# A change to a kernel

A Trainium2 kernel in raw Bass. Each change is traced through the code before it is run; then its result is given, and at the end why.

## The inputs

From the reference program:

~~~python
kernel_name = 'mk_seq_preln_d1_jaxref_r8_75e587'
~~~

The reference program's inputs, by name, type and shape:

~~~text
L0_attn_hidden: float32 [4, 512, 256]
L0_attn_memory: float32 [256, 128]
L0_attn_Wq: float32 [1024, 256]
L0_attn_Wk: float32 [1024, 128]
L0_attn_Wv: float32 [1024, 128]
L0_attn_Wo: float32 [256, 1024]
L0_attn_log_beta: float32 [8]
L0_attn_g_state: float32 [256]
L0_attn_b_state: float32 [256]
L0_attn_g_mem: float32 [128]
L0_attn_b_mem: float32 [128]
L0_ffn_ln1_w: float32 [256]
L0_ffn_ln2_w: float32 [256]
L0_ffn_wq: float32 [256, 2048]
L0_ffn_wk: float32 [256, 2048]
L0_ffn_wv: float32 [256, 2048]
L0_ffn_wo: float32 [2048, 256]
L0_ffn_gate_w: float32 [16, 256]
L0_ffn_eg_w: float32 [16, 176, 256]
L0_ffn_eu_w: float32 [16, 176, 256]
L0_ffn_ed_w: float32 [16, 256, 176]
L0_ffn_sg_w: float32 [352, 256]
L0_ffn_su_w: float32 [352, 256]
L0_ffn_sd_w: float32 [256, 352]
~~~

## The kernel

This version passes the check below. Parts that the changes do not touch are left out, as marked.

~~~python
import concourse.bass as bass
from concourse import mybir
from contextlib import ExitStack
F32 = mybir.dt.float32
F32R = mybir.dt.float32r
BF16 = mybir.dt.bfloat16
I32 = mybir.dt.int32
ALU = mybir.AluOpType
ACT = mybir.ActivationFunctionType
AX = mybir.AxisListType
P = 128
B, S, D = 4, 512, 256
DC = D // P
TB = S // P
NT = B * TB
MH, MD, MN = 8, 128, 256
# ... lines 17 to 25 stand in the diff
ITEM = 2 * EI
CHUNKS = (P, P, ITEM - 2 * P)
NCH = len(CHUNKS)
ITEMS = 1 + E // 2
SPLIT = 4097.0
GUARD = 3e38
DVE_STEPS = 33
ROUTER_STEPS = 42
class Tally:
    def __init__(self, per_body=0, before=0):
        self.per_body, self.before, self.n = per_body, before, 0
    def more(self):
        self.n += 1
        return self.n
    def value(self, i, n):
        return i * self.per_body + (self.before + n) if self.per_body else self.before + n
    def check(self):
        assert self.n == self.per_body, (self.n, self.per_body)
def inverse_root(dve, y, arg, half, term, step_done, steps, i=0):
    dve.tensor_scalar(half.bitcast(I32), arg.bitcast(I32), 1, None, ALU.arith_shift_right).then_inc(step_done, 1)
    dve.wait_ge(step_done, steps.value(i, steps.more()))
    dve.tensor_scalar(y.bitcast(I32), half.bitcast(I32), -1.0, float(0x5F3759DF), ALU.mult, ALU.add).then_inc(step_done, 1)
    dve.wait_ge(step_done, steps.value(i, steps.more()))
    dve.tensor_scalar(half, arg, -0.5, None, ALU.mult).then_inc(step_done, 1)
    dve.wait_ge(step_done, steps.value(i, steps.more()))
    for _ in range(4):
# ... lines 52 to 57 left out
def setup(nc, io, ps, x_all, fold, stats, consts):
    ctx = ExitStack()
    with ctx:
        tile = lambda n, s, d=F32: ctx.enter_context(nc.sbuf_tensor(n, s, d))
        sem = lambda n: ctx.enter_context(nc.semaphore(n))
# ... lines 63 to 74 left out
        bn = tile("bn_setup", [P, NT + NC, 6])
# ... lines 76 to 78 left out
        ident, mask_bias, ident_bf, mask_bf = consts
        memory_in, small_in, kv_w_in, q_w_in, o_w_in = (sem(n) for n in ("memory_in", "small_in", "kv_w_in", "q_w_in", "o_w_in"))
        tokens_in = [sem(f"tokens_in{b}") for b in range(B)]
        const_step, stats_done, root_done, memory_done = (sem(n) for n in ("const_step", "stats_done", "root_done", "memory_done"))
# ... lines 83 to 85 left out
        block = ctx.enter_context(nc.Block())
        @block.sync
        def _(sp):
            sp.dma_start(memory[:, :, :], io["memory"].rearrange("(c p) d -> p c d", p=P)).then_inc(memory_in, 16)
            for dst, name in ((g_mem, "g_mem"), (b_mem, "b_mem")):
                sp.dma_start(dst[:, :], io[name].rearrange("(p a) -> p a", a=1)).then_inc(small_in, 16)
            sp.dma_start(half_beta[:, :], io["log_beta"].rearrange("(a h) -> a h", a=1).to_broadcast([P, MH])).then_inc(small_in, 16)
            sp.dma_start(stats["gains"][:, :, :], io["gains"]).then_inc(small_in, 16)
            sp.dma_start(wkT[:, :], io["wkT"]).then_inc(kv_w_in, 16)
            sp.dma_start(wvT[:, :], io["wvT"]).then_inc(kv_w_in, 16)
            sp.dma_start(wq[:, :, :], io["wq_m"].rearrange("(h p) d -> p h d", p=P)).then_inc(q_w_in, 16)
            sp.dma_start(woT[:, :, :], io["woT"].rearrange("(h p) d -> p h d", p=P)).then_inc(o_w_in, 16)
        @block.gpsimd
        def _(pool):
            pool.memset(ident[:, :], 0.0).then_inc(const_step, 1)
            pool.memset(mask_bias[:, :], 0.0).then_inc(const_step, 1)
            pool.wait_ge(const_step, 2)
            pool.affine_select(out=ident[:, :], in_=ident[:, :], compare_op=ALU.not_equal, fill=1.0,
                               base=0, pattern=[[-1, P]], channel_multiplier=1).then_inc(const_step, 1)
            pool.affine_select(out=mask_bias[:, :], in_=mask_bias[:, :], compare_op=ALU.is_ge, fill=-1e30,
                               base=0, pattern=[[-1, P]], channel_multiplier=1).then_inc(const_step, 1)
            pool.wait_ge(const_step, 4)
            pool.tensor_copy(ident_bf[:, :], ident[:, :]).then_inc(const_step, 1)
            pool.tensor_copy(mask_bf[:, :], mask_bias[:, :]).then_inc(const_step, 1)
        @block.scalar
        def _(act):
# ... lines 112 to 133 left out
        def _(dve):
# ... lines 135 to 149 left out
            dve.tensor_copy(stats["mean"][:, :], mv[:, 0:NT, 0])
# ... lines 151 to 166 left out
        def _(pe):
# ... lines 168 to 201 left out
def shared(nc, tile, sem):
    m = Shared()
    m.y = tile("y", [P, TB, D])
    m.tT = tile("tT", [P, DC, S])
    m.cwT = tile("cwT", [E, S])
# ... lines 207 to 216 stand in the diff
    m.scores_done, m.max_ready, m.exp_done = sem("scores_done"), sem("max_ready"), sem("exp_done")
    m.w_mid_ready = sem("w_mid_ready")
    m.w_hi_ready, m.w_lo_ready, m.hT_split = sem("w_hi_ready"), sem("w_lo_ready"), sem("hT_split")
    m.rinv_ready, m.prob_ready = sem("rinv_ready"), sem("prob_ready")
    m.pT_done, m.pT_act_saved, m.pT_dve_saved = sem("pT_done"), sem("pT_act_saved"), sem("pT_dve_saved")
    m.o_done, m.o_saved, m.ao_done = sem("o_done"), sem("o_saved"), sem("ao_done")
    m.gate_done, m.shifted_ready, m.e_ready = sem("gate_done"), sem("shifted_ready"), sem("e_ready")
    m.cw_ready, m.cwT_done, m.cwT_ready = sem("cw_ready"), sem("cwT_done"), sem("cwT_ready")
    m.wgu_in, m.wd_in, m.cwB_in = ([sem(f"{n}{e}") for e in range(2)] for n in ("wgu_in", "wd_in", "cwB_in"))
    m.gu_done, m.silu_done, m.weighted_ready, m.hidden_ready = sem("gu_done"), sem("silu_done"), sem("weighted_ready"), sem("hidden_ready")
    m.down_done, m.result_ready, m.out_stored = sem("down_done"), sem("result_ready"), sem("out_stored")
    return m
def credits(nc, m):
    with nc.Block() as block:
        @block.tensor
        def _(pe):
            pe.sem_inc(m.qkv_done, 6)
        @block.scalar
        def _(act):
            act.sem_inc(m.R_ready, 2)
            act.sem_inc(m.exp_done, TB)
            act.sem_inc(m.pT_act_saved, 1)
            act.sem_inc(m.o_saved, 2)
        @block.vector
        def _(dve):
            dve.sem_inc(m.v_saved, 1)
            dve.sem_inc(m.pT_dve_saved, 1)
            dve.sem_inc(m.hidden_ready, 2)
class Experts:
    def __init__(self, nc, ctx, m, ps, io, out, b, banks):
        tile = lambda n, s, d=F32: ctx.enter_context(nc.sbuf_tensor(n, s, d))
        self.m, self.ps, self.io, self.out, self.b = m, ps, io, out, b
        self.banks = banks
        self.lag = 1 if banks[0] == banks[1] else 2
        self.wgu = tile(f"wgu_{self.lag}", [P, 2, 2, DC, ITEM])
        self.wd = tile(f"wd_{self.lag}", [P, 2, NCH, D])
        self.cwB = tile(f"cwB_{self.lag}", [P, 2, NCH, S])
        self.act_g = tile(f"act_g_{self.lag}", [P, 2, S])
# ... lines 255 to 261 left out
    def load_d(self, sp, idx, e):
        rows = self.io["wd"][idx * 2 + e]
        sp.dma_start(self.wd[:, e, 0:2, :], rows[0:2 * P, :].rearrange("(c p) n -> p c n", p=P)).then_inc(self.m.wd_in[e], 16)
        sp.dma_start(self.wd[0:CHUNKS[2], e, 2, :], rows[2 * P:ITEM, :]).then_inc(self.m.wd_in[e], 16)
    def sync(self, sp, router):
# ... lines 267 to 274 left out
        def item(idx, e):
            n = lambda k: b * (ITEMS * NCH) + (idx * (2 * NCH) + (NCH * e + k))
            sp.wait_ge(m.gu_done, n(-NCH))
# ... lines 278 to 280 left out
        def weights(idx, e):
            sp.wait_ge(m.weighted_ready, b * (NCH * (ITEMS - 1)) + (idx * (2 * NCH) + NCH * (e - 2)))
# ... lines 283 to 291 left out
    def pool(self, pool):
        m, b = self.m, self.b
        with pool.Fori(0, (ITEMS - 1) // 2) as i:
            for e in (1, 0):
                pool.wait_ge(m.cwB_in[e], b * (64 * (ITEMS // 2)) + (i * 64 + 64))
                for c, rows in enumerate(CHUNKS):
                    k = NCH * (2 - e) + c
# ... lines 299 to 311 stand in the diff
        last.then_inc(m.gu_done, 1)
    def down(self, pe, n, c, e, idx, par, start=False, stop=False):
        m, b = self.m, self.b
        if c == 0:
            pe.wait_ge(m.wd_in[e], b * (32 * (5 - e)) + (idx * 32 + 32))
        pe.wait_ge(m.hidden_ready, b * (ITEMS * NCH) + (n + 3))
        rows = CHUNKS[c]
        for t in range(TB):
            last = pe.matmul(self.ps[4 + t // 2][:, (t % 2) * D:(t % 2 + 1) * D], self.hidden[0:rows, par, t * P:(t + 1) * P],
                             self.wd[0:rows, e, c, :], start=start and t % 2 == 0, stop=stop and t % 2 == 1)
        if stop:
            last.then_inc(m.down_done, 1)
    def silu(self, act, n, c, par):
        m, b, rows = self.m, self.b, CHUNKS[c]
        act.wait_ge(m.gu_done, b * (ITEMS * NCH) + (n + 1))
        act.activation(self.act_g[0:rows, par, :], self.ps[self.banks[par][0]][0:rows, :], ACT.Silu).then_inc(m.silu_done, 1)
    def hide(self, dve, n, c, par, routed):
        m, b, rows = self.m, self.b, CHUNKS[c]
        if routed:
            dve.wait_ge(m.weighted_ready, b * (NCH * (ITEMS - 1)) + (n - NCH + 1))
        else:
            dve.wait_ge(m.silu_done, b * (ITEMS * NCH) + (n + 1))
# ... lines 334 to 341 left out
class Router:
    def __init__(self, nc, ctx, m, ps, io, x_all, stats, hn, b, where):
        tile = lambda n, s, d=F32: ctx.enter_context(nc.sbuf_tensor(f"{n}_{where}", s, d))
        self.m, self.ps, self.io, self.b = m, ps, io, b
        self.x_all, self.stats, self.hn = x_all, stats, hn
        self.bn, self.mv = tile("bn_y", [P, TB, 6]), tile("mv_y", [P, TB, 2])
        self.arg, self.root, self.half, self.term = (tile(n, [P, TB]) for n in ("arg_y", "root_y", "half_y", "term_y"))
# ... lines 349 to 361 left out
        sp.nop(nofuse=True)
    def normalise_tokens(self, dve):
        m, b, bn, mv, arg, root = self.m, self.b, self.bn, self.mv, self.arg, self.root
# ... lines 365 to 369 left out
        dve.nop(nofuse=True)
# ... lines 371 to 408 left out
    def transpose(self, pe, ident):
        m, b = self.m, self.b
        pe.wait_ge(m.cw_ready, b + 1)
        for t in range(TB):
            last = pe.transpose(self.ps[3][0:E, t * P:(t + 1) * P], self.cw[:, t, :], ident[:, :])
        last.then_inc(m.cwT_done, 1)
# ... lines 415 to 425 left out
        dve.nop(nofuse=True)
# ... lines 427 to 430 left out
        dve.nop(nofuse=True)
# ... lines 432 to 456 left out
def experts_alone(nc, m, ps, io, out, x_all, stats, consts, b):
    with ExitStack() as ctx:
# ... lines 459 to 462 left out
        block = ctx.enter_context(nc.Block())
        PAIRS = (ITEMS - 1) // 2
        @block.sync
        def _(sp):
            x.sync(sp, router)
            sp.wait_ge(m.out_stored, 16 * B)
        @block.gpsimd
        def _(pool):
            x.pool(pool)
        @block.tensor
        def _(pe):
# ... lines 474 to 481 left out
            with pe.Fori(0, PAIRS) as i:
                for k in range(2 * NCH):
                    item, c = divmod(k, NCH)
                    x.gate_up(pe, i * (2 * NCH) + (NCH + k), c, 1 - item, i + item, (NCH + k) % 2)
                    before, c = divmod(k - 1, NCH)
# ... lines 487 to 489 left out
        def _(act):
            router.keep_tokens(act)
            for c in range(NCH):
                x.silu(act, c, c, c % 2)
                if c == 0:
                    router.exponentials(act)
            with act.Fori(0, PAIRS) as i:
                for k in range(2 * NCH):
                    x.silu(act, i * (2 * NCH) + (NCH + k), k % NCH, (NCH + k) % 2)
        @block.vector
        def _(dve):
# ... lines 501 to 508 left out
            with dve.Fori(0, PAIRS) as i:
                for k in range(2 * NCH):
                    x.hide(dve, i * (2 * NCH) + (NCH + k), k % NCH, (NCH + k) % 2, True)
            x.result(dve)
def memory_attention(nc, m, io, out, ps, x_all, fold, stats, consts, b, beside):
    PAIRS = ((0, 1), (2, 3))
    ctx = ExitStack()
    with ctx:
# ... lines 517 to 534 stand in the diff
        experts = Experts(nc, ctx, m, ps, io, out, b - 1, ((6, 7), (6, 7))) if beside else None
# ... lines 536 to 551 stand in the diff
                if s == 0:
                    pe.wait_ge(m.hT_ready, b * TB + (t + 1))
                else:
                    pe.wait_ge(m.wT_ready, b * (NS * 4) + (4 * nth(s - 1, t) + 4))
                for u in range(4 * half, 4 * half + 4):
                    bank, at = ps[score_bank(s, t, u)], (u % 2) * MN
                    if nth(s, t) == 0:
                        pass
                    elif u % 2 == 0 and nth(s, t) == 1:
                        pe.wait_ge(m.R_ready, b * (NS * 4) + (2 + u // 2 + 1))
                    elif u % 2 == 0:
                        pe.wait_ge(m.R_ready, b * (NS * 4) + (4 * nth(s, t) + u // 2 + 1))
                    for c in range(NC):
                        lhsT, rhs = (hT[:, t, c, :], fold["A"][:, u, c, :]) if s == 0 else (wT[:, t, u, c, :], fold["G"][:, u, c, :])
                        last = pe.matmul(bank[:, at:at + MN], lhsT, rhs, start=(c == 0), stop=(c == NC - 1))
                    if u % 2:
# ... lines 568 to 577 stand in the diff
                                pe.wait_ge(m.cwT_ready, b)
                        elif s == STEPS - 1 and t == 2 and u < 4:
                            pe.wait_ge(m.x_ready, b * TB + 2)
# ... lines 581 to 587 stand in the diff
                pe.wait_ge(m.wT_ready, b * (NS * 4) + (4 * nth(STEPS - 1, t - t % 2 + 1) + 4))
                for u in range(MH):
                    for c in range(NC):
# ... lines 591 to 605 stand in the diff
                    pe.wait_ge(m.hT_ready, b * TB + (t - 1))
                for c in range(DC):
                    last = pe.transpose(ps[2 + t % 2][:, c * P:(c + 1) * P], xn[:, t, c * P:(c + 1) * P], ident[:, :])
                last.then_inc(m.xnT_done, 1)
            for t in PAIRS[0]:
                for half in range(2):
                    scores(t, 0, half)
                    if beside and (t, half) == (0, 1):
                        router.transpose_tokens(pe, ident)
                    if beside and (t, half) == (1, 0):
                        pe.wait_ge(m.hT_ready, b * TB + TB)
                        router.products(pe)
            if beside:
                router.transpose(pe, ident)
            for s in range(STEPS):
                for pair, other in (PAIRS, PAIRS[::-1]):
# ... lines 622 to 665 stand in the diff
                    act.activation(wT[:, t, u:u + 2, :, :], ps[2 + (u // 2) % 2][:, :], ACT.Square).then_inc(m.wT_ready, 1)
            def chunk(n):
                if beside and 0 <= n < ITEMS * NCH:
                    experts.silu(act, n, n % NCH, n % 2)
            for t in range(TB):
                act.wait_ge(m.xnT_done, b * TB + (t + 1))
                for c in range(DC):
                    last = act.activation(hT[:, t, c, :], ps[2 + t % 2][:, c * P:(c + 1) * P], ACT.Identity,
                                          bias=stats["gains"][:, 1, c:c + 1], scale=stats["gains"][:, 0, c:c + 1])
                last.then_inc(m.hT_ready, 1)
            for t in PAIRS[0]:
                for half in range(2):
                    save_scores(t, 0, half)
                    if beside and (t, half) == (0, 1):
                        router.keep_tokens(act)
                    if beside and (t, half) == (1, 0):
                        router.exponentials(act)
            for s in range(STEPS):
# ... lines 684 to 708 stand in the diff
                                  stats["scale"][:, bass.ds(b * TB + t, 1)], ALU.subtract, ALU.mult).then_inc(m.xn_ready, 1)
            if beside:
                router.normalise_tokens(dve)
            def maxima(t, s, half):
                for j in (2 * half, 2 * half + 1):
                    dve.wait_ge(m.mem_scores_done, b * (NS * 4) + (4 * nth(s, t) + j + 1))
                    dve.tensor_reduce(mx[:, t, 2 * j:2 * j + 2], ps[score_bank(s, t, 2 * j)][:, :].rearrange("p (u n) -> p u n", u=2),
                                                   op=ALU.max, axis=AX.X).then_inc(m.max_done, 1)
                    max_n.more()
# ... lines 718 to 805 stand in the diff
                    dve.tensor_tensor(x_all[:, b * TB + t, :], x_all[:, b * TB + t, :], ps[2 + t % 2][:, 0:D], ALU.add).then_inc(m.x_ready, 1)
            for t in PAIRS[0]:
                for half in range(2):
                    maxima(t, 0, half)
                    if beside and (t, half) == (1, 0):
                        router.select(dve)
            if beside:
                router.normalise(dve)
                router.keep_transposed(dve)
# ... lines 815 to 838 stand in the diff
    with ctx:
        tile = lambda n, s, d=F32: ctx.enter_context(nc.sbuf_tensor(f"{n}_{where}", s, d))
        ident, _, ident_bf, mask_bf = consts
        wo = tile("wo", [P, H, D])
        wqkv = tile("wqkv", [P, 2, 3, DC, HD])
# ... lines 844 to 854 left out
        bn = tile("bn_d", [P, TB, 6])
        mv = tile("mv_d", [P, TB, 2])
        arg, root, half, term = (tile(n, [P, 2 * TB]) for n in ("arg", "root", "half", "term"))
        nmax, rowsum, rinv = tile("nmax", [P, TB]), tile("rowsum", [P, TB]), tile("rinv", [P, TB])
        block = ctx.enter_context(nc.Block())
        T_GROUPS = ((6, (0,)), (7, (1, 3)), (6, (2,)))
        @block.sync
        def _(sp):
            with sp.Fori(0, H // 2) as i:
                for e in range(2):
                    sp.wait_ge(m.qkv_done, b * (3 * H) + (i * 6 + (3 * e + 3)))
                    sp.dma_start(wqkv[:, e, :, :, :], io["wqkv"][i * 2 + e]).then_inc(m.wqkv_in[e], 16)
        @block.gpsimd
        def _(pool):
# ... lines 869 to 885 left out
        def _(pe):
# ... lines 887 to 918 left out
            def scores(b, h):
                g = b * H + h
                pe.wait_ge(m.qk_saved, g * 2 + 2)
                for t in range(TB):
                    pe.wait_ge(m.exp_done, g * TB + (t + 1))
                    pe.matmul(ps[t][:, 0:(t + 1) * P], qT[:, t * P:(t + 1) * P], kT[:, 0:(t + 1) * P], start=True, stop=False)
                    pe.matmul(ps[t][:, t * P:(t + 1) * P], ident_bf[:, :], mask_bf[:, :], start=False, stop=True).then_inc(m.scores_done, 1)
            def transpose_prob(b, h):
                g = b * H + h
                pe.wait_ge(m.prob_ready, g * TB + TB)
                for k, (bank, tiles) in enumerate(T_GROUPS):
# ... lines 930 to 935 left out
                    at = 0
# ... lines 937 to 973 left out
        def _(act):
# ... lines 975 to 1008 left out
        def _(dve):
# ... lines 1010 to 1082 left out
def program(nc, io, out):
    ctx = ExitStack()
    with ctx:
        tile = lambda n, s, d=F32: ctx.enter_context(nc.sbuf_tensor(n, s, d))
        sem = lambda n: ctx.enter_context(nc.semaphore(n))
        ps = [ctx.enter_context(nc.psum_tensor(f"bank{k}", [P, 512], F32)) for k in range(8)]
        x_all = tile("x_all", [P, NT, D])
        consts = (tile("ident", [P, P]), tile("mask_bias", [P, P]), tile("ident_bf", [P, P], BF16), tile("mask_bf", [P, P], BF16))
        stats = {"mean": tile("mean", [P, NT]), "scale": tile("scale", [P, NT + NC]), "gains": tile("gains", [P, 4, DC])}
# ... lines 1092 to 1095 left out
        memory_attention(nc, m, io, out, ps, x_all, fold, stats, consts, 0, beside=False)
# ... lines 1097 to 1102 left out
def kernel(**inputs):
# ... lines 1104 to 1106 left out
    at = {k: np.asarray(v) for k, v in inputs.items()}
# ... lines 1108 to 1115 left out
    rows = [np.concatenate([at[f + s_w], at[f + e_w].reshape(E * EI, D)]) for s_w, e_w in (("sg_w", "eg_w"), ("su_w", "eu_w"))]
    by_item = [r.reshape(ITEMS, ITEM, DC, P).transpose(0, 3, 2, 1) for r in rows]
    down = np.concatenate([at[f + "sd_w"].T, at[f + "ed_w"].transpose(0, 2, 1).reshape(E * EI, D)]).reshape(ITEMS, ITEM, D)
# ... lines 1119 to 1124 left out
    io = {k: nc.dram_tensor("in_" + k, v.shape, mybir.dt.from_np(v.dtype), kind="ExternalInput").ap() for k, v in laid.items()}
# ... lines 1126 to 1128 left out
~~~

## The check

Each version is built for the chip and then run in the instruction-level simulator with its race detector on. The run must end, and the outputs must be finite and agree with the reference within bounds. A version can fail by a data race, a semaphore race, a deadlock, NaN or inf, wrong values, a read of memory that it has not written, or a refusal by the build. The simulator fills memory that was never written with NaN and refuses most reads of bytes that still belong to an earlier tile.

## Change 1, to the kernel above

~~~diff
--- before.py
+++ after.py
@@ -17,9 +17,16 @@
 NC = MN // P
 STEPS = 3
 LN_EPS = 1e-5
-NEWTON = 5
-ACT_HEADS = 4
-DVE_HEADS = MH - ACT_HEADS
+DUOS = MH // 2
+ACT_DUOS = 2
+POOL_DUOS = DUOS - ACT_DUOS
+FINAL_DUOS = 2
+FINAL_ACT = 2 * DUOS - FINAL_DUOS
+EVALS = 4
+NEWTON = 2
+SLOTS = 5
+SMALL_OPS = 52
+BIG = 3e38
 H, HD = 16, 128
 RMS_EPS = 1e-6
 E, TOPK, EI = 16, 6, 176
@@ -207,10 +214,10 @@
     m.cw_dram = nc.dram_tensor("cw_dram", (E, S), F32, kind="Internal").ap()
     m.xn_ready, m.xnT_done, m.hT_ready = sem("xn_ready"), sem("xnT_done"), sem("hT_ready")
     m.mem_scores_done, m.mem_max_ready, m.R_ready = sem("mem_scores_done"), sem("mem_max_ready"), sem("R_ready")
-    m.tau_ready, m.act_sums, m.r_final = sem("tau_ready"), sem("act_sums"), sem("r_final")
+    m.tau_ready, m.r_final_dve, m.r_final_act = sem("tau_ready"), sem("r_final_dve"), sem("r_final_act")
     m.rT_done, m.wT_ready, m.out_done, m.x_ready = sem("rT_done"), sem("wT_ready"), sem("out_done"), sem("x_ready")
-    m.relu_done, m.stats_done, m.small_done, m.max_done = sem("relu_done"), sem("mem_stats_done"), sem("small_done"), sem("max_done")
-    m.act_relu, m.router_step = sem("act_relu"), sem("router_step")
+    m.stats_done, m.small_done, m.max_done = sem("mem_stats_done"), sem("small_done"), sem("max_done")
+    m.act_relu, m.pool_relu, m.router_step = sem("act_relu"), sem("pool_relu"), sem("router_step")
     m.wqkv_in, m.wo_in, m.gate_in, m.cw_stored = [sem("wqkv_in0"), sem("wqkv_in1")], sem("wo_in"), sem("gate_in"), sem("cw_stored")
     m.dve_step, m.norm_ready, m.normT_done, m.normT_ready = sem("dve_step"), sem("norm_ready"), sem("normT_done"), sem("normT_ready")
     m.qkv_done, m.qk_saved, m.v_saved = sem("qkv_done"), sem("qk_saved"), sem("v_saved")
@@ -299,13 +306,27 @@
                     pool.wait_ge(m.silu_done, b * (ITEMS * NCH) + (i * (2 * NCH) + k + 1))
                     pool.tensor_tensor(self.act_g[0:rows, k % 2, :], self.act_g[0:rows, k % 2, :], self.cwB[0:rows, e, c, :], ALU.mult) \
                         .then_inc(m.weighted_ready, 1)
+    def weigh(self, pool, n):
+        m, b = self.m, self.b
+        item, c = divmod(n, NCH)
+        rows, e = CHUNKS[c], item % 2
+        if c == 0:
+            pool.wait_ge(m.cwB_in[e], b * (64 * (ITEMS // 2)) + ((item - 1) // 2 * 64 + 64))
+        pool.wait_ge(m.silu_done, b * (ITEMS * NCH) + (n + 1))
+        pool.tensor_tensor(self.act_g[0:rows, n % 2, :], self.act_g[0:rows, n % 2, :], self.cwB[0:rows, e, c, :], ALU.mult) \
+            .then_inc(m.weighted_ready, 1)
     def gate_up(self, pe, n, c, e, idx, par):
         m, b = self.m, self.b
         if c == 0:
             pe.wait_ge(m.wgu_in[e], b * (16 * (5 - e)) + (idx * 16 + 16))
-        pe.wait_ge(m.hidden_ready, b * (ITEMS * NCH) + (n + (3 - self.lag)))
+        if self.lag == 2:
+            pe.wait_ge(m.hidden_ready, b * (ITEMS * NCH) + (n + 1))
         rows = CHUNKS[c]
         for which in range(2):
+            if self.lag == 1 and n > 0 and which == 0:
+                pe.wait_ge(m.silu_done, b * (ITEMS * NCH) + n)
+            if self.lag == 1 and which == 1:
+                pe.wait_ge(m.hidden_ready, b * (ITEMS * NCH) + (n + 2))
             for k in range(DC):
                 last = pe.matmul(self.ps[self.banks[par][which]][0:rows, :], self.wgu[:, e, which, k, c * P:c * P + rows], m.tT[:, k, :],
                                  start=(k == 0), stop=(k == DC - 1))
@@ -517,18 +538,16 @@
         tile = lambda n, s, d=F32: ctx.enter_context(nc.sbuf_tensor(f"{n}_{beside}", s, d))
         xn = tile("xn", [P, TB, D])
         hT = tile("hT_m", [P, TB, DC, P])
-        R = tile("R", [P, TB, MH, MN])
-        r = tile("r", [P, 2, DVE_HEADS, MN])
-        r_act = tile("r_act", [P, 2, ACT_HEADS, MN])
+        R = tile("R", [P, TB, DUOS, MN, 2])
+        r = tile("r", [P, 2, DUOS, MN, 2])
         wT = tile("wT", [P, TB, MH, NC, P])
         mx = tile("mx", [P, TB, MH])
         one_less_max = tile("one_less_max", [P, TB, MH])
         neg_tau = tile("neg_tau", [P, TB, MH])
-        bn = tile("bn", [P, TB, MH, 6])
-        halves = tile("halves", [P, TB, MH, 2, 2])
-        sums = tile("sums", [P, TB, MH, 2])
-        den = tile("den", [P, TB, MH])
-        num = tile("num", [P, TB, MH])
+        tau = tile("tau", [P, 2, MH])
+        bn = tile("bn", [P, 2, 2, DUOS, 6])
+        s2 = tile("s2", [P, 2, 2, MH])
+        sq, den, num, step, inv, u, w, z = (tile(n, [P, 2, MH]) for n in ("sq", "den", "num", "step", "inv", "u_m", "w_m", "z_m"))
         ident = consts[0]
         parts = [(wT[:, TB - 1, t, :, :], [wT[:, TB - 1, t, c, :] for c in range(DC)]) for t in range(TB)]
         router = Router(nc, ctx, m, ps, io, x_all, stats, parts, b - 1, "beside") if beside else None
@@ -536,16 +555,38 @@
         block = ctx.enter_context(nc.Block())
         NS = STEPS * TB
         nth = lambda s, t: s * TB + t
-        HALVES = {k: ((k - 1) // 2, (k - 1) % 2) for k in range(1, 5)}
+        turn = lambda s, pair: s * 2 + pair[0] // 2
         score_bank = lambda s, t, u: (0, 1, 6, 7)[u // 2] if nth(s, t) < 2 else (u // 2) % 2
-        tick = lambda s, pair, k: (s * 2 + pair[0] // 2) * NEWTON + k
+        slot = lambda s, pair, k: turn(s, pair) * SLOTS + k
+        ORDER = tuple((i, j) for i in range(2) for j in (0, 2, 1, 3))
         if beside:
             @block.sync
             def _(sp):
                 experts.sync(sp, router)
-            @block.gpsimd
-            def _(pool):
-                experts.pool(pool)
+        @block.gpsimd
+        def _(pool):
+            pool_n = Tally(per_body=STEPS * 2 * (EVALS - 1) * 2 * POOL_DUOS)
+            def chunk(n):
+                if beside and NCH <= n < ITEMS * NCH:
+                    experts.weigh(pool, n)
+            def sweep(pair, k, s):
+                pool.wait_ge(m.tau_ready, b * (STEPS * 2 * EVALS) + (turn(s, pair) * EVALS + k))
+                pool.nop(nofuse=True)
+                for i in range(2):
+                    for j in range(ACT_DUOS, DUOS):
+                        for e in range(2):
+                            last = pool.tensor_scalar(r[:, i, j, :, e], R[:, pair[i], j, :, e], BIG, tau[:, i, 2 * j + e:2 * j + e + 1],
+                                                      ALU.min, ALU.max)
+                        last.then_inc(m.pool_relu, 1)
+                        pool_n.more()
+            for s in range(STEPS):
+                for pair in PAIRS:
+                    chunk(slot(s, pair, 0) - 1)
+                    chunk(slot(s, pair, 0))
+                    for k in range(1, EVALS):
+                        sweep(pair, k, s)
+                        chunk(slot(s, pair, k))
+            pool_n.check()
         @block.tensor
         def _(pe):
             def scores(t, s, half):
@@ -568,10 +609,13 @@
                         last.then_inc(m.mem_scores_done, 1)
             def transpose_r(t, s):
                 n = nth(s, t)
-                pe.wait_ge(m.r_final, b * NS + (n + 1))
                 for u in range(MH):
                     bank, at = ps[2 + (u // 2) % 2], (u % 2) * MN
                     if u % 2 == 0:
+                        if t % 2 == 0 and u // 2 < FINAL_DUOS:
+                            pe.wait_ge(m.r_final_dve, b * (STEPS * 2 * FINAL_DUOS) + (n // 2 * FINAL_DUOS + u // 2 + 1))
+                        else:
+                            pe.wait_ge(m.r_final_act, b * (STEPS * 2 * FINAL_ACT) + (n // 2 * FINAL_ACT + (t % 2) * DUOS + u // 2 - FINAL_DUOS + 1))
                         if n == 0 and u < 4:
                             pe.wait_ge(m.hT_ready, b * TB + TB)
                             if beside:
@@ -581,7 +625,7 @@
                         else:
                             pe.wait_ge(m.wT_ready, b * (NS * 4) + (4 * n + u // 2 - 1))
                     for c in range(NC):
-                        last = pe.transpose(bank[:, at + c * P:at + (c + 1) * P], R[:, t, u, c * P:(c + 1) * P], ident[:, :])
+                        last = pe.transpose(bank[:, at + c * P:at + (c + 1) * P], R[:, t, u // 2, c * P:(c + 1) * P, u % 2], ident[:, :])
                     if u % 2:
                         last.then_inc(m.rT_done, 1)
             def project(t):
@@ -591,15 +635,16 @@
                         last = pe.matmul(ps[2 + t % 2][:, 0:D], wT[:, t, u, c, :], fold["O"][:, u, c, :],
                                          start=(u == 0 and c == 0), stop=(u == MH - 1 and c == NC - 1))
                 last.then_inc(m.out_done, 1)
-            def chunk(n):
+            def up(n):
                 if beside and n == 0:
                     pe.wait_ge(m.R_ready, b * (NS * 4) + (2 + 2 * 4))
                 if beside and n < ITEMS * NCH:
                     j, c = divmod(n, NCH)
                     experts.gate_up(pe, n, c, j % 2, j // 2, n % 2)
-                if beside and 1 <= n <= ITEMS * NCH:
-                    j, c = divmod(n - 1, NCH)
-                    experts.down(pe, n - 1, c, j % 2, j // 2, (n - 1) % 2, start=(n == 1), stop=(n == ITEMS * NCH))
+            def down(n):
+                if beside and 0 <= n < ITEMS * NCH:
+                    j, c = divmod(n, NCH)
+                    experts.down(pe, n, c, j % 2, j // 2, n % 2, start=(n == 0), stop=(n == ITEMS * NCH - 1))
             for t in range(TB):
                 pe.wait_ge(m.xn_ready, b * TB + (t + 1))
                 if t >= 2:
@@ -622,44 +667,53 @@
                     coming = s if pair == PAIRS[0] else s + 1
                     last_s = s - 1 if pair == PAIRS[0] else s
                     if last_s >= 0:
-                        for t in other:
-                            transpose_r(t, last_s)
-                    chunk(tick(s, pair, 0))
-                    for k in range(1, NEWTON):
-                        i, half = HALVES[k]
+                        transpose_r(other[0], last_s)
+                    up(slot(s, pair, 0))
+                    down(slot(s, pair, 0) - 1)
+                    if coming < STEPS:
+                        scores(other[0], coming, 0)
+                    up(slot(s, pair, 1))
+                    if last_s >= 0:
+                        transpose_r(other[1], last_s)
+                    down(slot(s, pair, 1) - 1)
+                    for k in range(2, SLOTS):
                         if coming < STEPS:
-                            scores(other[i], coming, half)
-                        chunk(tick(s, pair, k))
-                        if coming == STEPS and k == NEWTON - 2:
-                            for t in other:
-                                project(t)
+                            scores(other[(k - 1) // 2], coming, (k - 1) % 2)
+                        elif k < 4:
+                            project(other[k - 2])
+                        up(slot(s, pair, k))
+                        down(slot(s, pair, k) - 1)
             for t in PAIRS[1]:
                 transpose_r(t, STEPS - 1)
             for t in PAIRS[1]:
                 project(t)
         @block.scalar
         def _(act):
-            relus = Tally(per_body=STEPS * TB * (NEWTON - 1) * ACT_HEADS)
+            act_n = Tally(per_body=STEPS * 2 * (EVALS - 1) * 2 * ACT_DUOS)
             def save_scores(t, s, half):
                 act.wait_ge(m.mem_max_ready, b * (NS * 2) + (2 * nth(s, t) + half + 1))
                 for u in range(4 * half, 4 * half + 4):
-                    last = act.activation(R[:, t, u, :], ps[score_bank(s, t, u)][:, (u % 2) * MN:(u % 2 + 1) * MN], ACT.Relu,
+                    last = act.activation(R[:, t, u // 2, :, u % 2], ps[score_bank(s, t, u)][:, (u % 2) * MN:(u % 2 + 1) * MN], ACT.Relu,
                                           bias=one_less_max[:, t, u:u + 1])
                     if u % 2:
                         last.then_inc(m.R_ready, 1)
-            def share(k, i, pair, s):
-                t = pair[i]
-                act.wait_ge(m.tau_ready, b * (NS * NEWTON) + (nth(s, pair[0]) * NEWTON + 2 * (k - 1) + i + 1))
-                for j in range(ACT_HEADS):
-                    u = DVE_HEADS + j
-                    act.activation(r_act[:, i, j, :], R[:, t, u, :], ACT.Relu, bias=neg_tau[:, t, u:u + 1],
-                                   accum_out=sums[:, t, u, 0:1]).then_inc(m.act_relu, 1)
-                    relus.more()
-                for j in range(ACT_HEADS):
-                    u = DVE_HEADS + j
-                    act.wait_ge(m.act_relu, relus.value(b, relus.n - ACT_HEADS + j + 1))
-                    last = act.activation(r_act[:, i, j, :], r_act[:, i, j, :], ACT.Square, accum_out=sums[:, t, u, 1:2])
-                last.then_inc(m.act_sums, 1)
+            def sweep(pair, k, s):
+                act.wait_ge(m.tau_ready, b * (STEPS * 2 * EVALS) + (turn(s, pair) * EVALS + k))
+                act.nop(nofuse=True)
+                for i in range(2):
+                    for j in range(ACT_DUOS):
+                        for e in range(2):
+                            last = act.activation(r[:, i, j, :, e], R[:, pair[i], j, :, e], ACT.Relu,
+                                                  bias=neg_tau[:, pair[i], 2 * j + e:2 * j + e + 1])
+                        last.then_inc(m.act_relu, 1)
+                        act_n.more()
+            def final(t, s, first):
+                act.wait_ge(m.tau_ready, b * (STEPS * 2 * EVALS) + (nth(s, t) // 2 * EVALS + EVALS))
+                act.nop(nofuse=True)
+                for j in range(first, DUOS):
+                    for e in range(2):
+                        last = act.activation(R[:, t, j, :, e], R[:, t, j, :, e], ACT.Relu, bias=neg_tau[:, t, 2 * j + e:2 * j + e + 1])
+                    last.then_inc(m.r_final_act, 1)
             def save_weights(t, s):
                 for u in range(0, MH, 2):
                     act.wait_ge(m.rT_done, b * (NS * 4) + (4 * nth(s, t) + u // 2 + 1))
@@ -684,25 +738,33 @@
                 for pair, other in (PAIRS, PAIRS[::-1]):
                     coming = s if pair == PAIRS[0] else s + 1
                     last_s = s - 1 if pair == PAIRS[0] else s
-                    chunk(tick(s, pair, 0) - 1)
+                    chunk(slot(s, pair, 0) - 1)
                     if last_s >= 0:
-                        for t in other:
-                            save_weights(t, last_s)
-                    for k in range(1, NEWTON):
-                        chunk(tick(s, pair, k) - 1)
-                        share(k, 0, pair, s)
-                        share(k, 1, pair, s)
-                        i, half = HALVES[k]
+                        final(other[0], last_s, FINAL_DUOS)
+                        save_weights(other[0], last_s)
+                    chunk(slot(s, pair, 0))
+                    if last_s >= 0:
+                        final(other[1], last_s, 0)
+                    for k in range(1, EVALS):
+                        sweep(pair, k, s)
+                        if k == 2 and last_s >= 0:
+                            save_weights(other[1], last_s)
                         if coming < STEPS:
-                            save_scores(other[i], coming, half)
-            for t in PAIRS[1]:
-                save_weights(t, STEPS - 1)
-            relus.check()
+                            save_scores(other[(k - 1) // 2], coming, (k - 1) % 2)
+                        chunk(slot(s, pair, k))
+                    if coming < STEPS:
+                        save_scores(other[1], coming, 1)
+            final(PAIRS[1][0], STEPS - 1, FINAL_DUOS)
+            save_weights(PAIRS[1][0], STEPS - 1)
+            final(PAIRS[1][1], STEPS - 1, 0)
+            save_weights(PAIRS[1][1], STEPS - 1)
+            act_n.check()
         @block.vector
         def _(dve):
-            relu_n = Tally(per_body=NS * (NEWTON - 1) * DVE_HEADS)
-            stats_n = Tally(per_body=NS * (MH + (NEWTON - 1) * DVE_HEADS))
-            small_n = Tally(per_body=NS * NEWTON * 8)
+            act_n = Tally(per_body=STEPS * 2 * (EVALS - 1) * 2 * ACT_DUOS)
+            pool_n = Tally(per_body=STEPS * 2 * (EVALS - 1) * 2 * POOL_DUOS)
+            stats_n = Tally(per_body=STEPS * 2 * EVALS * 2 * DUOS)
+            small_n = Tally(per_body=STEPS * 2 * SMALL_OPS)
             max_n = Tally(per_body=NS * 4)
             for t in range(TB):
                 dve.tensor_scalar(xn[:, t, :], x_all[:, b * TB + t, :], stats["mean"][:, bass.ds(b * TB + t, 1)],
@@ -718,88 +780,110 @@
                 dve.wait_ge(m.max_done, max_n.value(b, max_n.n))
                 heads = slice(4 * half, 4 * half + 4)
                 dve.tensor_scalar(one_less_max[:, t, heads], mx[:, t, heads], -1.0, 1.0, ALU.mult, ALU.add).then_inc(m.mem_max_ready, 1)
-            sums_end = {}
-            small_at = {}
-            def taus(t, k, s):
-                return b * (NS * NEWTON) + (nth(s, t - t % 2) * NEWTON + 2 * k + t % 2 + 1)
-            def update(t, k, s, i):
-                w = MH if k == 0 else DVE_HEADS
-                bnv = bn[:, t, 0:w, :].rearrange("p u (e q) -> p u e q", e=2)
-                if i == 0:
-                    dve.wait_ge(m.stats_done, stats_n.value(b, sums_end[t]))
-                    dve.tensor_tensor(halves[:, t, 0:w, 1, :], bnv[:, :, :, 1], bnv[:, :, :, 1], ALU.mult).then_inc(m.small_done, 1)
-                    small_at[t] = small_n.more()
-                elif i == 1:
-                    dve.tensor_scalar(halves[:, t, 0:w, 0, :], bnv[:, :, :, 1], MN / 2.0, None, ALU.mult).then_inc(m.small_done, 1)
+            def first_sums(pair, s):
+                for i, t in enumerate(pair):
+                    for j in range(DUOS):
+                        dve.wait_ge(m.R_ready, b * (NS * 4) + (2 + 4 * nth(s, t) + j + 1))
+                        dve.bn_stats(bn[:, 0, i, j, :], R[:, t, j, :, :].rearrange("p n e -> p (n e)")).then_inc(m.stats_done, 1)
+                        stats_n.more()
+            def sums(k):
+                for i, j in ORDER:
+                    if j < ACT_DUOS:
+                        dve.wait_ge(m.act_relu, act_n.value(b, act_n.more()))
+                    else:
+                        dve.wait_ge(m.pool_relu, pool_n.value(b, pool_n.more()))
+                    dve.bn_stats(bn[:, k % 2, i, j, :], r[:, i, j, :, :].rearrange("p n e -> p (n e)")).then_inc(m.stats_done, 1)
+                    stats_n.more()
+            def second_moment(pair, k):
+                bnv = bn[:, k % 2, :, :, :].rearrange("p i j (e q) -> p i (j e) q", e=2)
+                mean, spread = bnv[:, :, :, 1], bnv[:, :, :, 2]
+                dve.wait_ge(m.stats_done, stats_n.value(b, stats_n.n))
+                dve.nop(nofuse=True)
+                if k > 0:
+                    there = slice(2 * ACT_DUOS, MH)
+                    dve.tensor_tensor(mean[:, :, there], mean[:, :, there], neg_tau[:, pair[0]:pair[0] + 2, there], ALU.add).then_inc(m.small_done, 1)
+                    dve.wait_ge(m.small_done, small_n.value(b, small_n.more()))
+                dve.tensor_tensor(sq[:, :, :], mean, mean, ALU.mult).then_inc(m.small_done, 1)
+                dve.wait_ge(m.small_done, small_n.value(b, small_n.more()))
+                dve.scalar_tensor_tensor(s2[:, k % 2, :, :], sq[:, :, :], float(MN), spread, ALU.mult, ALU.add).then_inc(m.small_done, 1)
+                dve.wait_ge(m.small_done, small_n.value(b, small_n.more()))
+                return mean, s2[:, k % 2, :, :]
+            def move(pair, k, change, by):
+                nt = neg_tau[:, pair[0]:pair[0] + 2, :]
+                if k == 0:
+                    dve.tensor_scalar(nt, change, -by, None, ALU.mult).then_inc(m.small_done, 1)
+                else:
+                    dve.scalar_tensor_tensor(nt, change, -by, nt, ALU.mult, ALU.add).then_inc(m.small_done, 1)
+                dve.wait_ge(m.small_done, small_n.value(b, small_n.more()))
+                dve.tensor_scalar(tau[:, :, :], nt, -1.0, None, ALU.mult).then_inc(m.tau_ready, 1)
+            def newton(pair, k):
+                mean, q = second_moment(pair, k)
+                dve.scalar_tensor_tensor(den[:, :, :], q, 3.0, mean, ALU.add, ALU.mult).then_inc(m.small_done, 1)
+                den_at = small_n.more()
+                dve.tensor_tensor(num[:, :, :], q, q, ALU.mult).then_inc(m.small_done, 1)
+                num_at = small_n.more()
+                dve.wait_ge(m.small_done, small_n.value(b, den_at))
+                dve.reciprocal(den[:, :, :], den[:, :, :]).then_inc(m.small_done, 1)
+                dve.wait_ge(m.small_done, small_n.value(b, small_n.more()))
+                dve.scalar_tensor_tensor(step[:, :, :], num[:, :, :], -1.0, den[:, :, :], ALU.add, ALU.mult).then_inc(m.small_done, 1)
+                dve.wait_ge(m.small_done, small_n.value(b, small_n.more()))
+                move(pair, k, step[:, :, :], 1.0 / MN)
+            def hermite(pair, k):
+                mean, q = second_moment(pair, k)
+                before = bn[:, 1 - k % 2, :, :, :].rearrange("p i j (e q) -> p i (j e) q", e=2)[:, :, :, 1]
+                dve.scalar_tensor_tensor(z[:, :, :], mean, 2.0, before, ALU.mult, ALU.add).then_inc(m.small_done, 1)
+                z_at = small_n.more()
+                dve.tensor_tensor(w[:, :, :], step[:, :, :], mean, ALU.mult).then_inc(m.small_done, 1)
+                w_at = small_n.more()
+                dve.tensor_tensor(u[:, :, :], s2[:, 1 - k % 2, :, :], q, ALU.subtract).then_inc(m.small_done, 1)
+                small_n.more()
+                dve.wait_ge(m.small_done, small_n.value(b, z_at))
+                dve.tensor_tensor(z[:, :, :], z[:, :, :], step[:, :, :], ALU.mult).then_inc(m.small_done, 1)
+                z_at = small_n.more()
+                dve.wait_ge(m.small_done, small_n.value(b, w_at))
+                dve.tensor_tensor(w[:, :, :], w[:, :, :], w[:, :, :], ALU.mult).then_inc(m.small_done, 1)
+                w_at = small_n.more()
+                dve.wait_ge(m.small_done, small_n.value(b, z_at))
+                dve.scalar_tensor_tensor(u[:, :, :], u[:, :, :], -1.5, z[:, :, :], ALU.mult, ALU.add).then_inc(m.small_done, 1)
+                u_at = small_n.more()
+                dve.wait_ge(m.small_done, small_n.value(b, w_at))
+                dve.reciprocal(w[:, :, :], w[:, :, :]).then_inc(m.small_done, 1)
+                w_at = small_n.more()
+                dve.wait_ge(m.small_done, small_n.value(b, u_at))
+                dve.scalar_tensor_tensor(u[:, :, :], q, -1.0, u[:, :, :], ALU.add, ALU.mult).then_inc(m.small_done, 1)
+                small_n.more()
+                dve.reciprocal(inv[:, :, :], mean).then_inc(m.small_done, 1)
+                inv_at = small_n.more()
+                dve.wait_ge(m.small_done, small_n.value(b, w_at + 1))
+                dve.scalar_tensor_tensor(z[:, :, :], w[:, :, :], 1e30, u[:, :, :], ALU.min, ALU.mult).then_inc(m.small_done, 1)
+                z_at = small_n.more()
+                dve.wait_ge(m.small_done, small_n.value(b, inv_at))
+                dve.scalar_tensor_tensor(num[:, :, :], q, -1.0, inv[:, :, :], ALU.add, ALU.mult).then_inc(m.small_done, 1)
+                num_at = small_n.more()
+                dve.wait_ge(m.small_done, small_n.value(b, z_at))
+                dve.tensor_scalar(z[:, :, :], z[:, :, :], 1.0, 0.5, ALU.add, ALU.max).then_inc(m.small_done, 1)
+                dve.wait_ge(m.small_done, small_n.value(b, small_n.more()))
+                dve.reciprocal(z[:, :, :], z[:, :, :]).then_inc(m.small_done, 1)
+                dve.wait_ge(m.small_done, small_n.value(b, small_n.more()))
+                dve.scalar_tensor_tensor(den[:, :, :], z[:, :, :], 1.0, num[:, :, :], ALU.add, ALU.mult).then_inc(m.small_done, 1)
+                dve.wait_ge(m.small_done, small_n.value(b, small_n.more()))
+                if k + 1 < EVALS:
+                    dve.tensor_scalar(step[:, :, :], den[:, :, :], 0.25, None, ALU.mult).then_inc(m.small_done, 1)
                     small_n.more()
-                    dve.wait_ge(m.small_done, small_n.value(b, small_at[t]))
-                    dve.scalar_tensor_tensor(halves[:, t, 0:w, 1, :], halves[:, t, 0:w, 1, :], MN / 2.0,
-                                             bnv[:, :, :, 2], ALU.mult, ALU.add).then_inc(m.small_done, 1)
-                    small_at[t] = small_n.more()
-                elif i == 2:
-                    dve.wait_ge(m.small_done, small_n.value(b, small_at[t]))
-                    dve.tensor_tensor(sums[:, t, 0:w, :], halves[:, t, 0:w, :, 0], halves[:, t, 0:w, :, 1], ALU.add).then_inc(m.small_done, 1)
-                    small_at[t] = small_n.more()
-                elif i == 4:
-                    dve.wait_ge(m.small_done, small_n.value(b, small_at[t]))
-                    if k > 0:
-                        dve.wait_ge(m.act_sums, b * (NS * (NEWTON - 1)) + (nth(s, t - t % 2) * (NEWTON - 1) + 2 * (k - 1) + t % 2 + 1))
-                    dve.scalar_tensor_tensor(den[:, t, :], sums[:, t, :, 1], 3.0, sums[:, t, :, 0], ALU.add, ALU.mult).then_inc(m.small_done, 1)
-                    small_at[t] = small_n.more()
-                    dve.tensor_tensor(num[:, t, :], sums[:, t, :, 1], sums[:, t, :, 1], ALU.mult).then_inc(m.small_done, 1)
-                    small_n.more()
-                elif i == 5:
-                    dve.wait_ge(m.small_done, small_n.value(b, small_at[t]))
-                    dve.reciprocal(den[:, t, :], den[:, t, :]).then_inc(m.small_done, 1)
-                    small_at[t] = small_n.more()
-                elif i == 6:
-                    dve.wait_ge(m.small_done, small_n.value(b, small_at[t]))
-                    dve.scalar_tensor_tensor(num[:, t, :], num[:, t, :], -1.0, den[:, t, :], ALU.add, ALU.mult).then_inc(m.small_done, 1)
-                    small_at[t] = small_n.more()
-                elif i == 7:
-                    dve.wait_ge(m.small_done, small_n.value(b, small_at[t]))
-                    if k == 0:
-                        dve.tensor_scalar(neg_tau[:, t, :], num[:, t, :], -1.0, None, ALU.mult).then_inc(m.tau_ready, 1)
-                    else:
-                        dve.tensor_tensor(neg_tau[:, t, :], neg_tau[:, t, :], num[:, t, :], ALU.subtract).then_inc(m.tau_ready, 1)
+                move(pair, k, den[:, :, :], 0.25 / MN)
+            def update(pair, k):
+                if k < NEWTON:
+                    newton(pair, k)
+                else:
+                    hermite(pair, k)
             def chunk(n):
                 if beside and 0 <= n < ITEMS * NCH:
                     experts.hide(dve, n, n % NCH, n % 2, n >= NCH)
-            def first_sweep(t, s, between):
-                for u in range(MH):
-                    dve.wait_ge(m.R_ready, b * (NS * 4) + (2 + 4 * nth(s, t) + u // 2 + 1))
-                    dve.bn_stats(bn[:, t, u, :], R[:, t, u, :]).then_inc(m.stats_done, 1)
-                    n = stats_n.more()
-                    if between:
-                        update(*between, u)
-                sums_end[t] = n
-            def sweep(t, k, s, between, n_chunk=-1):
-                dve.wait_ge(m.tau_ready, taus(t, k - 1, s))
-                first = relu_n.n
-                part = 0
-                for u in range(DVE_HEADS + 1):
-                    if u < DVE_HEADS:
-                        dve.tensor_scalar(r[:, t % 2, u, :], R[:, t, u, :], neg_tau[:, t, u:u + 1], 0.0, ALU.add, ALU.max).then_inc(m.relu_done, 1)
-                        relu_n.more()
-                        if u == 0:
-                            chunk(n_chunk)
-                        if part < 8:
-                            update(*between, part)
-                            part += 1
-                    if u >= 1:
-                        dve.wait_ge(m.relu_done, relu_n.value(b, first + u))
-                        dve.bn_stats(bn[:, t, u - 1, :], r[:, t % 2, u - 1, :]).then_inc(m.stats_done, 1)
-                        sums_end[t] = stats_n.more()
-                        if part < 8:
-                            update(*between, part)
-                            part += 1
-            def final(t, s, between):
-                dve.wait_ge(m.tau_ready, taus(t, NEWTON - 1, s))
-                for u in range(MH):
-                    last = dve.tensor_scalar(R[:, t, u, :], R[:, t, u, :], neg_tau[:, t, u:u + 1], 0.0, ALU.add, ALU.max)
-                    if between:
-                        update(*between, u)
-                last.then_inc(m.r_final, 1)
+            def final(t, s):
+                for j in range(FINAL_DUOS):
+                    for e in range(2):
+                        last = dve.tensor_scalar(R[:, t, j, :, e], R[:, t, j, :, e], neg_tau[:, t, 2 * j + e:2 * j + e + 1], 0.0, ALU.add, ALU.max)
+                    last.then_inc(m.r_final_dve, 1)
             def output(pair):
                 for t in pair:
                     dve.wait_ge(m.out_done, b * TB + (t + 1))
@@ -815,24 +899,34 @@
             for s in range(STEPS):
                 for pair, other in (PAIRS, PAIRS[::-1]):
                     coming = s if pair == PAIRS[0] else s + 1
-                    a, z = pair
-                    first_sweep(a, s, None)
-                    chunk(tick(s, pair, 0) - 1)
-                    first_sweep(z, s, (a, 0, s))
-                    for k in range(1, NEWTON):
-                        i, half = HALVES[k]
-                        sweep(a, k, s, (z, k - 1, s))
-                        sweep(z, k, s, (a, k, s), tick(s, pair, k) - 1)
+                    last_s = s - 1 if pair == PAIRS[0] else s
+                    if last_s >= 0:
+                        dve.wait_ge(m.small_done, small_n.value(b, small_n.n))
+                        dve.nop(nofuse=True)
+                        final(other[0], last_s)
+                    chunk(slot(s, pair, 0) - 1)
+                    first_sums(pair, s)
+                    update(pair, 0)
+                    chunk(slot(s, pair, 0))
+                    for k in range(1, EVALS):
                         if coming < STEPS:
-                            maxima(other[i], coming, half)
-                        if coming == STEPS and k == NEWTON - 1:
-                            output(other)
-                    final(a, s, (z, NEWTON - 1, s))
-                    final(z, s, None)
+                            maxima(other[(k - 1) // 2], coming, (k - 1) % 2)
+                        if k > 1:
+                            chunk(slot(s, pair, k - 1))
+                        sums(k)
+                        update(pair, k)
+                    if coming < STEPS:
+                        maxima(other[1], coming, 1)
+                    else:
+                        output(other)
+                    chunk(slot(s, pair, EVALS - 1))
+            dve.wait_ge(m.small_done, small_n.value(b, small_n.n))
+            dve.nop(nofuse=True)
+            final(PAIRS[1][0], STEPS - 1)
             if beside:
                 experts.result(dve)
             output(PAIRS[1])
-            for tally in (relu_n, stats_n, small_n, max_n):
+            for tally in (act_n, pool_n, stats_n, small_n, max_n):
                 tally.check()
 def causal_attention(nc, m, io, ps, x_all, stats, consts, b, where):
     ctx = ExitStack()
~~~

### Trace

1. The diff, hunk by hunk.
 - Constants: DUOS=4, ACT_DUOS=2, POOL_DUOS=2, FINAL_DUOS=2, FINAL_ACT=6, EVALS=4, NEWTON=2, SLOTS=5, SMALL_OPS=52.
 - Semaphores: `r_final`, `act_sums` and `relu_done` go; `r_final_dve`, `r_final_act` and `pool_relu` come.
 - `weigh` is added. `gate_up` with lag 1 splits its wait between banks 6 and 7.
 - Tiles: `R` and `r` become duo-interleaved; `bn` is reshaped; `tau`, `s2` and small [P,2,MH] tiles appear.
 - GpSimd gets a `sweep` over duos 2 and 3. TensorE gets new `transpose_r` waits and a reordered loop.
 - ScalarE gets `sweep` and `final`. VectorE gets `first_sums`, `sums`, `newton`, `hermite`, `final`.

2. Tallies, since `check` asserts. Small operations: newton k=0 has 2+4+1=7; k=1 has 3+4+1=8; hermite k=2 has 3 for the moment, 14 up to `den`, 1 for `step`, 1 in `move`, so 19; k=3 has 18. The sum is 52=SMALL_OPS. Stats: 4 evaluations of 8 give 32 = EVALS*2*DUOS. `act_n` and `pool_n`: 3*2*2=12 per turn on both sides. Maxima: four per (t,s), 48. No assertion fires.

3. `weigh` against the old loop. For n=3, item 1, e=1, the wait is 64; for n=6, item 2, e=0, 64; for n=9, item 3, 128. The old `i*64+64` with k=NCH*(2-e)+c gives the same n, parity and rows. GpSimd calls chunk for slot0-1, slot0, then 1, 2, 3, so every n from 3 to 26 is met once.

4. `gate_up` at lag 1: can bank 6 be overwritten while read? `pe.wait_ge(m.silu_done, b * (ITEMS * NCH) + n)` holds it until silu n-1 completes, and silu reads `banks[par][0]`. Bank 7 waits `n + 2`; with the credit of 2 that is n hides. For n=0 `up` waits R_ready at 10, which is all saves of tiles 0 and 1, the users of banks 6 and 7. `gu_done` still follows both halves, so `act_g` at the same parity is free. The body of `hide` is left out. The order up(n), down(n-1), up(n+1) on TensorE is kept, so `hidden` reuse is as before.

5. Layout. `bn_stats` on R[:, t, j] flattened "(n e)" has 512 elements; even entries are head 2j, odd ones 2j+1. "(j e)" has strides 6 and 3, which merge to 3, so mean is [P,2,8], aligned with `neg_tau[:, pair[0]:pair[0]+2, :]`. The old code used index 2 as count times variance with count MN/2; now the count is MN, and `float(MN)` matches.

6. The GpSimd sweep computes max(min(R,BIG),tau). Its mean exceeds the relu mean by tau, and `mean[:, :, there] + neg_tau` with there=4:8 removes it for duos 2 and 3; the spread needs no change. Negative tau gives R-tau on both paths. Operands are SBUF fp32, so the PSUM ban on that engine is not touched. One increment for two instructions: each core takes its share in order, so the second one's completion covers the first, and neither reads the other's output.

7. The mathematics. Newton: (q²-1)/((q+3)·mean)/MN equals the old step. Hermite: u=(m0+2m1)h-1.5(q0-q1), so f''h²=-4u, and z=(q-1)u/(hm)²=-L. The step 0.25(1+1/(1-L))(q-1)/(MN·mean) is super-Halley. For a flat row with R=1: tau goes 0.988, 0.877, then 0.936 against the exact 0.9375, and the next step closes it. Here `step` holds MN times the last move at both k=2 and k=3, and `before` is the corrected mean of the other parity.

8. Can `dve.reciprocal(w)` meet zero? Only if the last step is exactly 0, when q is exactly 1. A later line takes min with 1e30, then multiplies u, which is also 0 through (q-1) or h. The result stays finite, though an inf could stand in `w` for one instruction.

9. VectorE read-after-write, where the Trainium skill says DRAIN does not protect. Numbering hermite from z1: w2, u3, z4 waits 1; w5 waits 2; u6 waits 4, which covers u3; reciprocal w7 waits 5; u8 waits 6; inv9; z10 waits `w_at + 1`=8; num11 waits 9; z12 waits 10; 13 and 14 wait their predecessors. `step` at 15 is covered by the wait after `move`. All reads are covered.

10. Cross-engine reuse. `neg_tau`, `tau` and `r` are rewritten only after `sums(k)` waited act_relu and pool_relu and stats_done was met. Is R overwritten early by `final`? ScalarE waits tau_ready at turn*4+4, issued after both sweeps; VectorE itself waited for both. VectorE takes duos 0 and 1 of even tiles, ScalarE the rest. The r_final_act index: even tile, duo 2 gives 6·turn+1; odd tile, duo 0 gives 6·turn+4-2+1=3. Both match the issue order. New scores into R come after wT_ready, hence after the transposes.

11. Deadlock, a middle turn. TensorE transposes other0 (VectorE finals first; ScalarE finals after silu of slot 4, whose up is already issued). up(slot0) needs hide(slot0-1), placed before `first_sums`. up(slot1) needs hide(slot0), after update 0, with GpSimd's chunk(slot0) ahead of sweep 1. transpose_r(other1) stalls at its third duo until `save_weights(other[1])`, after sweep 2; that needs update 1, which needs maxima(other0,0), whose scores were issued before up(slot1). Then scores(other0,1) feed maxima at k=2, hide(slot1) frees up(slot2), and the same chain reaches up(slot4) through hide(slot3). No cycle.

12. The last turn: project(0) at k=2 waits wT_ready for tile 1, written after sweep 2. output(other) raises x_ready to 2 before transpose_r(2) reuses banks 2 and 3. down(26) with stop falls at k=2. The first turn skips transposes and finals through `last_s >= 0`.

13. Weighing: no certain fault was met. The weakest points are a transient inf in step 8 and numerical agreement. The riskiest new access is the in-place `final` on R beside GpSimd's reads, closed by `dve.wait_ge(m.pool_relu, ...)` ahead of tau_ready. The forecast is that it passes.

Verdict before the run: it passes the check (chance of passing: 80 in 100).

### Result

The version produced NaN or inf.

~~~text
NonfiniteError: w_m_False has 39 nonfinite elements, 1.904296875%
~~~

## Trying a fix

Step 8 found it: `w_m_False` is tile `w`, 128 × 2 × 8 = 2048 elements, and 39 are 1.904296875%. `dve.reciprocal(w[:, :, :], w[:, :, :])` stores inf for a zero square. The later min with 1e30 comes too late; the divisor needs a positive floor.

~~~diff
--- before.py
+++ after.py
@@ -26,5 +26,5 @@
 NEWTON = 2
 SLOTS = 5
-SMALL_OPS = 52
+SMALL_OPS = 54
 BIG = 3e38
 H, HD = 16, 128
@@ -843,4 +843,6 @@
                 dve.wait_ge(m.small_done, small_n.value(b, w_at))
                 dve.tensor_tensor(w[:, :, :], w[:, :, :], w[:, :, :], ALU.mult).then_inc(m.small_done, 1)
+                dve.wait_ge(m.small_done, small_n.value(b, small_n.more()))
+                dve.tensor_scalar(w[:, :, :], w[:, :, :], 1e-30, None, ALU.max).then_inc(m.small_done, 1)
                 w_at = small_n.more()
                 dve.wait_ge(m.small_done, small_n.value(b, z_at))
~~~

The floor of 1e-30 keeps the reciprocal finite, and an exactly zero step still gives a zero product. `hermite` runs twice a turn, so two added operations make `SMALL_OPS` 54; the new wait orders the square before the floor, and `w_at` then names the floor. No tile is added. A numerical or ordering fault hidden behind the early stop remains possible. Chance of passing: 81 in 100.

The patched version passed the check.

The run confirms that a floor ahead of the reciprocal clears the message; the patched version was not run on a chip. It only quiets the check: the clamp by 1e30 already kept the values formed from `w` finite. It also adds a wait for the square ahead of the independent update of `u`, which does not need it. The floor could stand after that update, ahead of the reciprocal. The `min` is now redundant.

## Why change 1 failed

The check decides: an inf stored in a tile and then read as float32 by a VectorE instruction, as `w` is here, is a failure, even where that reader clamps it. A row that has settled, with `q` exactly 1, is the likely source of a zero `step`.

Before the change the only reciprocal in the update was of `den`, which is the first sum multiplied by the second sum plus 3, and which stays positive at convergence.

By the code, a chip whose reciprocal of 0 is inf would clamp it and continue with finite values, so probably only the checker objects; that was not run.

The trace in hindsight. Step 8 reached the very instruction and closed it wrongly: "The result stays finite, though an inf could stand in `w` for one instruction." It assumed that only what flows onward counts. Nor would the inf stand "for one instruction": the line with `ALU.min` writes `z`, so `w` keeps the inf until a later `hermite` call rewrites it. An exact zero in `step` is to be expected where `q` has converged to 1, and many elements over several turns give it many chances.

Step 8 was right that `u` "is also 0 through (q-1) or h". A zero `step` leaves `neg_tau` where it was, so the next sweep repeats the same values and `q` equals `s2[:, 1 - k % 2, :, :]`. With the clamp the product is 0, and `1.0, 0.5, ALU.add, ALU.max` makes it 1 before the next reciprocal.

The operation counts in step 2 and the waits in step 9 recount correctly. The patched version adds one operation to each of the two `hermite` calls of a turn, which is why its count is 54.

To carry over. When a change adds a reciprocal of a quantity that goes to zero at convergence, such as a squared step, check that the clamp comes before the reciprocal; under a checker that refuses an inf in what an instruction reads, a clamp after it is too late.
